# A change to a kernel

A Trainium2 kernel in Tile for eight cores. Each change is traced through the code before it is run; then its result is given, and at the end why.

## The inputs

From the reference program:

~~~python
kernel_name = 'mk_hybrid_d1_jaxref_r4_f223ac'
~~~

The reference program's inputs, by name, type and shape, before any split over the cores:

~~~text
L0_attn_a_hidden_states: bfloat16 [4, 512, 512]
L0_attn_a_Wq: bfloat16 [512, 512]
L0_attn_a_bq: bfloat16 [512]
L0_attn_a_Wk: bfloat16 [512, 512]
L0_attn_a_bk: bfloat16 [512]
L0_attn_a_Wv: bfloat16 [512, 512]
L0_attn_a_bv: bfloat16 [512]
L0_attn_a_Wo: bfloat16 [512, 512]
L0_attn_a_bo: bfloat16 [512]
L0_attn_a_truth_gate: bfloat16 [1]
L0_attn_a_balance_gate: bfloat16 [1]
L0_attn_a_order_gate: bfloat16 [1]
L0_attn_a_justice_gate: bfloat16 [1]
L0_attn_a_harmony_gate: bfloat16 [1]
L0_attn_b_in_proj_w: bfloat16 [1024, 512]
L0_attn_b_gate_proj_w: bfloat16 [1024, 512]
L0_attn_b_out_proj_w: bfloat16 [512, 1024]
L0_attn_b_conv_w: bfloat16 [1024, 4]
L0_attn_b_conv_b: bfloat16 [1024]
L0_attn_b_dt_w: bfloat16 [16, 64]
L0_attn_b_dt_b: bfloat16 [16]
L0_attn_b_A_log: bfloat16 [16, 64]
L0_attn_b_Bp: bfloat16 [16, 64]
L0_attn_b_Cp: bfloat16 [16, 64]
L0_attn_b_Dp: bfloat16 [16, 64]
L0_ffn_gate_w: bfloat16 [512, 1536]
L0_ffn_up_w: bfloat16 [512, 1536]
L0_ffn_down_w: bfloat16 [1536, 512]
L0_ffn_gate_scale: bfloat16 [1536]
L0_ffn_up_scale: bfloat16 [1536]
L0_ffn_down_scale: bfloat16 [512]
~~~

## The kernel

This version passes the check below.

~~~python
import numpy as np
import concourse.bass as bass
from concourse import mybir
from concourse.masks import make_identity
BF = mybir.dt.bfloat16
F32 = mybir.dt.float32
U16 = mybir.dt.uint16
AF = mybir.ActivationFunctionType
ALU = mybir.AluOpType
AX = mybir.AxisListType
PAIR = ("core_a", "core_b")
ALL8 = ("core_a", "core_b", "hbm")
A_ = "L0_attn_a_"
B_ = "L0_attn_b_"
F_ = "L0_ffn_"
def input_shard_spec():
    return {
        A_ + "hidden_states": (PAIR, None, None),
        A_ + "Wq": (PAIR, "hbm"),
        A_ + "Wk": (PAIR, "hbm"),
        A_ + "Wv": (PAIR, "hbm"),
        A_ + "Wo": (PAIR, "hbm"),
        B_ + "in_proj_w": (ALL8, None),
        B_ + "gate_proj_w": (ALL8, None),
        B_ + "out_proj_w": (None, ALL8),
        F_ + "gate_w": (PAIR, "hbm"),
        F_ + "up_w": (PAIR, "hbm"),
        F_ + "down_w": (PAIR, "hbm"),
        F_ + "down_scale": ("hbm",),
    }
def kernel(tc, ins, outs):
    nc = tc.nc
    v, s, gp, pe, sy = nc.vector, nc.scalar, nc.gpsimd, nc.tensor, nc.sync
    out = outs[0][:, :, :].flatten_outer_dims()
    x = ins[A_ + "hidden_states"]
    prev = np.zeros((8, 8), np.float32)
    for r in range(1, 8, 2):
        prev[r, r - 1] = 1.0
    prev_t = nc.inline_tensor(prev, name="prev_onehot")
    pid_sy = sy.partition_id()
    pid_pe = pe.partition_id()
    h_sy = sy.snap(pid_sy % 2)
    w_off = pe.snap((pid_pe % 2) * 1024)
    v_off = pe.snap((pid_pe % 2) * 2)
    a_off = pe.snap((pid_pe // 2) * 1024 + (pid_pe % 2) * 256)
    with tc.sbuf_pool(name="sb", bufs=1) as sb, tc.sbuf_pool(name="wk", bufs=3) as wk, tc.psum_pool(
        name="ps", bufs=2
    ) as ps:
        ap_cm = tc.sbuf_pool(name="ap", bufs=1)
        ap = ap_cm.__enter__()
        TAGS = {"s": 3, "st": 2, "g": 3}
        def bank(shape, dt=F32, tag="g"):
            return ps.tile(shape, dt, name="bk_" + tag, tag=tag, bufs=TAGS[tag])
        qkv = ("k", "q", "v")
        wraw = {}
        for n in qkv:
            wraw[n] = ap.tile([128, 256], BF, name="wraw_" + n)
        xt = [ap.tile([128, 512], BF, name=f"x{t}") for t in range(2)]
        x23 = ap.tile([128, 2, 512], BF, name="x23")
        xt = [xt[0][:], xt[1][:], x23[:, 0, :], x23[:, 1, :]]
        gates = ap.tile([128, 2], BF, name="gates")
        wraw["wo"] = ap.tile([128, 256], BF, name="wraw_wo")
        fraw = ap.tile([128, 3, 768], BF, name="fraw")
        s.dma_start(out=wraw["k"][:], in_=ins[A_ + "Wk"][:, :])
        s.dma_start(out=wraw["q"][:], in_=ins[A_ + "Wq"][:, :])
        for t in range(2):
            sy.dma_start(out=xt[t], in_=x[0, 128 * t : 128 * t + 128, :])
        sy.dma_start(out=x23[:], in_=x[0, 256:512, :].rearrange("(t p) d -> p t d", p=128))
        prm = ap.tile([4, 128], BF, name="prm")
        prmv = ap.tile([4, 128], BF, name="prmv")
        v1 = lambda n: ins[n][:].rearrange("(t p) -> t p", p=128)
        v2 = lambda n: ins[n][:, :].flatten().rearrange("(t p) -> t p", p=128)
        sy.dma_start(out=gates[:, 0:1], in_=ins[A_ + "order_gate"][:].partition_broadcast(128))
        sy.dma_start(out=gates[:, 1:2], in_=ins[A_ + "justice_gate"][:].partition_broadcast(128))
        sy.dma_start(out=prm[2:4, :], in_=v1(A_ + "bk")[bass.ds(h_sy * 2, 2), :])
        sy.dma_start(out=prm[0:2, :], in_=v1(A_ + "bq")[bass.ds(h_sy * 2, 2), :])
        sy.dma_start(out=wraw["v"][:], in_=ins[A_ + "Wv"][:, :])
        sy.dma_start(out=wraw["wo"][:], in_=ins[A_ + "Wo"][:, :])
        sy.dma_start(out=fraw[:, 1, :], in_=ins[F_ + "up_w"][:, :])
        sy.dma_start(out=fraw[:, 0, :], in_=ins[F_ + "gate_w"][:, :])
        sy.dma_start(
            out=fraw[:, 2, :].rearrange("p (t c) -> p t c", t=3),
            in_=ins[F_ + "down_w"][:, :].rearrange("(t p) c -> p t c", p=128),
        )
        sy.dma_start(out=prmv[:], in_=v1(A_ + "bv"))
        dsb = ap.tile([128, 256], BF, name="dsb")
        sy.dma_start(out=dsb[:], in_=ins[F_ + "down_scale"][:].partition_broadcast(128))
        mraw = ap.tile([128, 3, 512], BF, name="mraw")
        sy.dma_start(out=mraw[:, 0, :], in_=ins[B_ + "in_proj_w"][:, :])
        sy.dma_start(out=mraw[:, 1, :], in_=ins[B_ + "gate_proj_w"][:, :])
        sy.dma_start(
            out=mraw[:, 2, :].rearrange("p (t c) -> p t c", t=4),
            in_=ins[B_ + "out_proj_w"][:, :].rearrange("(t p) c -> p t c", p=128),
        )
        cwr = ap.tile([8, 128, 4], BF, name="cwr")
        sy.dma_start(out=cwr[:], in_=ins[B_ + "conv_w"][:, :].rearrange("(t p) k -> t p k", p=128))
        prm2 = ap.tile([72, 128], BF, name="prm2")
        sy.dma_start(out=prm2[0:8, :], in_=v1(B_ + "conv_b"))
        for i, n in enumerate(("A_log", "Bp", "Cp", "Dp", "dt_w")):
            sy.dma_start(out=prm2[8 + 8 * i : 16 + 8 * i, :], in_=v2(B_ + n))
        sy.dma_start(out=prm2[48:60, :], in_=v1(F_ + "gate_scale"))
        sy.dma_start(out=prm2[60:72, :], in_=v1(F_ + "up_scale"))
        xo = ap.tile([128, 2, 512], BF, name="xo")
        sy.dma_start(
            out=xo[:], in_=x[0, bass.ds(h_sy * 256, 256), :].rearrange("(t p) d -> p t d", p=128)
        )
        bob = ap.tile([128, 512], BF, name="bob")
        sy.dma_start(out=bob[:], in_=ins[A_ + "bo"][:].partition_broadcast(128))
        dtb0 = ap.tile([16, 1], BF, name="dtb0")
        sy.dma_start(out=dtb0[:], in_=ins[B_ + "dt_b"][:].unsqueeze(1))
        oneh = sb.tile([128, 8], F32, name="oneh")
        sy.dma_start(out=oneh[:], in_=prev_t[bass.ds(pid_sy, 1), :].to_broadcast([128, 8]))
        cc_tiles = {}
        sizes = dict(k=256, q=256, v=256, wo=256, gu=1536, dn=768, mam=1536, halo=12)
        for nm, f in sizes.items():
            cc_tiles[nm] = (ap if f == 256 else sb).tile([128, 8, f], BF, name="r_" + nm)
        cc_tiles["st"] = sb.tile([128, 8, 8], F32, name="r_st")
        cc_tiles["f0"] = sb.tile([128, 8, 512], BF, name="r_f0")
        cc_tiles["f1"] = sb.tile([128, 8, 512], BF, name="r_f1")
        cc_tiles["a0"] = cc_tiles["f0"]
        cc_tiles["a1"] = cc_tiles["f1"]
        for h in range(2):
            cc_tiles[f"g{h}"] = cc_tiles["f1"][:].rearrange("p (a r) f -> p a (r f)", a=2)[:, h, :].rearrange(
                "p (r f) -> p r f", r=8
            )
        order = list(cc_tiles)
        with tc.collective(
            replica_groups=[list(range(8))], shared_outs=[cc_tiles[n][:] for n in order if n not in ("a0", "a1", "g0", "g1")], sems=len(order)
        ) as cc, tc.manual_schedule(
            engines={
                mybir.EngineType.PE,
                mybir.EngineType.Activation,
                mybir.EngineType.DVE,
                mybir.EngineType.Pool,
            }
        ):
            sem = dict(zip(order, cc.sems))
            def share(nm, src):
                inc = cc.remote_dma_broadcast_einops(
                    cc_tiles[nm][:], src, remote_sem=sem[nm], repeat="R p f -> S p R f"
                )
                cc.wait_inc(sem[nm], inc, acquire=[cc_tiles[nm][:]])
                return cc_tiles[nm][:]
            idn = sb.tile([128, 128], BF, name="idn")
            make_identity(nc, idn[:])
            mhalf = sb.tile([128, 2], F32, name="mhalf")
            gp.memset(mhalf[:], -0.5)
            x1 = sb.tile([128, 2, 512], F32, name="x1")
            pos = x1[:, 0, :]
            gp.iota(pos, pattern=[[1, 512]], base=0, channel_multiplier=0, allow_small_or_imprecise_dtypes=True)
            warm = sb.tile([128, 1], F32, name="warm")
            v.memset(warm[:], 0.0)
            s.activation(warm[:], warm[:], AF.Exp)
            wz = sb.tile([128, 512], BF, name="wz")
            v.memset(wz[:], 0.0)
            def warm_pe(n, tag="g"):
                p = bank([128, 512], tag=tag)
                for _ in range(n):
                    pe.matmul(p[:], lhsT=wz[:, 0:128], rhs=wz[:, 0:512], start=True, stop=True)
            pz = bank([128, 512])
            pe.matmul(pz[:, 0:128], lhsT=wz[:, bass.ds(v_off, 128)], rhs=wz[:, 0:128], start=True, stop=True)
            warm_pe(5)
            mx = ap.tile([128, 8, 128], BF, name="mx")
            v.memset(mx[:], 0.0)
            VA = ap.tile([128, 4, 8, 33], BF, name="VA")
            post = ap.tile([128, 4], F32, name="post")
            gp.iota(post[:], pattern=[[128, 4]], base=0, channel_multiplier=1, allow_small_or_imprecise_dtypes=True)
            eob = ap.tile([128, 4], F32, name="eob")
            mk = ap.tile([128, 2], F32, name="mk")
            me = ap.tile([128, 2], F32, name="me")
            mk4 = ap.tile([128, 4], F32, name="mk4")
            for j in range(2):
                v.tensor_reduce(
                    mk[:, j : j + 1], idn[:].rearrange("p (a b c) -> p a b c", a=2, b=2)[:, :, j, :], op=ALU.add, axis=AX.XY
                )
                v.reduce_sum(mk4[:, 2 * j : 2 * j + 2], idn[:, 64 * j : 64 * j + 64].rearrange("p (i c) -> p i c", i=2), axis=AX.X)
                v.reduce_sum(me[:, j : j + 1], idn[:, 32 * (1 - j) : 128 : 64], axis=AX.X)
            def ln_stats(tiles):
                n = len(tiles)
                st = wk.tile([128, n, 6], F32, name="ln_st")
                ag = wk.tile([128, n, 2], F32, name="ln_ag")
                rs = wk.tile([128, n], F32, name="ln_rs")
                for i, t in enumerate(tiles):
                    v.bn_stats(st[:, i, :], t)
                    v.bn_aggr(ag[:, i, :], st[:, i, :])
                v.tensor_scalar(rs[:], ag[:, :, 1], 1e-5, None, op0=ALU.add)
                gp.tensor_tensor(rs[:], rs[:], mhalf[:, 0:n], op=ALU.pow)
                return ag, rs
            def ln_apply(dst, src, sc, i=0):
                ag, rs = sc
                v.tensor_scalar(dst, src, ag[:, i, 0:1], rs[:, i : i + 1], op0=ALU.subtract, op1=ALU.mult)
            def transpose4(dst, src, evac, tag="g"):
                p = bank([128, 4, 128], BF, tag=tag)
                for k in range(4):
                    pe.transpose(p[:, k, :], src(k), idn[:])
                evac(dst, p[:])
            W = {}
            wts = {}
            def att_w(n):
                wt = ap.tile([128, 2, 128], BF, name="wt_" + n)
                p = bank([128, 2, 128], BF, tag="st")
                for j in range(2):
                    pe.transpose(p[:, j, :], wraw[n][:, 128 * j : 128 * j + 128], idn[:])
                s.copy(wt[:], p[:])
                wts[n] = wt
            def att_send(n):
                W[n] = share(n, wts[n][:].rearrange("p b c -> p (b c)"))
            ff_t = ap.tile([128, 3, 768], BF, name="ff_t")
            mgs = {}
            def quant_a(i, e=v):
                e16 = wk.tile([128, 768], U16, name="e16", bufs=1)
                mgs[i] = mg = wk.tile([128, 768], BF, name="mg", bufs=3)
                v.tensor_single_scalar(e16[:], fraw[:, i, :].bitcast(U16), 0x7F80, op=ALU.bitwise_and)
                e.tensor_scalar(mg[:], e16[:].bitcast(BF), 2.0**-6, 1.5 * 2.0**20, op0=ALU.max, op1=ALU.mult)
            def quant_b(i, e):
                sm = wk.tile([128, 768], F32, name="smag", bufs=2)
                e.tensor_tensor(sm[:], fraw[:, i, :], mgs[i][:], op=ALU.add)
                e.tensor_tensor(ff_t[:, i, :], sm[:], mgs[i][:], op=ALU.subtract)
            xT = ap.tile([128, 4, 512], BF, name="xT")
            xn = [wk.tile([128, 512], BF, name="xn", bufs=4) for _ in range(4)]
            def xt_tile(t):
                transpose4(
                    xT[:, :, 128 * t : 128 * t + 128],
                    lambda k: xn[t][:, 128 * k : 128 * k + 128],
                    v.tensor_copy if t % 2 else s.copy,
                )
            cst = sb.tile([128, 2], F32, name="cst")
            isq = 1.0 / np.sqrt(32.0)
            sig = sb.tile([128, 2], F32, name="sig")
            pq = ap.tile([128, 8], F32, name="pq")
            ob = ap.tile([128, 512], BF, name="ob")
            bqs = ap.tile([128, 2], F32, name="bqs")
            kb = ap.tile([128, 2, 2], F32, name="kb")
            qb = ap.tile([128, 4, 2], F32, name="qb")
            qsc = ap.tile([128, 4], F32, name="qsc")
            bq, bk, bv = pq[:, 0:2], pq[:, 2:4], pq[:, 4:8]
            def consts():
                v.tensor_scalar(
                    cst[:, 1:2], sig[:, 1:2], float(-0.05 * isq), float(0.95 * isq), op0=ALU.mult, op1=ALU.add
                )
                v.tensor_scalar(bqs[:], bq, cst[:, 1:2], None, op0=ALU.mult)
                v.tensor_scalar(qsc[:], mk4[:], cst[:, 1:2], None, op0=ALU.mult)
                v.tensor_tensor(
                    qb[:],
                    bqs[:].unsqueeze(1).to_broadcast([128, 4, 2]),
                    mk4[:].unsqueeze(2).to_broadcast([128, 4, 2]),
                    op=ALU.mult,
                )
            def consts2():
                v.tensor_scalar(
                    cst[:, 0:1], sig[:, 0:1], 0.5 * 0.05 / 512, 0.5 * 0.05 / 512, op0=ALU.mult, op1=ALU.add
                )
                v.tensor_scalar(ob[:], pos, cst[:, 0:1], None, op0=ALU.mult)
            QA = [[ap.tile([128, 512], BF, name=f"QA{g}{j}") for j in range(4)] for g in range(2)]
            KA = [[ap.tile([128, 512], BF, name=f"KA{g}{j}") for j in range(2)] for g in range(2)]
            att = [ap.tile([128, 2, 256], BF, name=f"att{q}") for q in range(2)]
            QTS = (0, 2, 1, 3)
            def evac2(es, dst, g, cs, p, sc, bi):
                for j in range(len(es)):
                    o, b, c = dst[g][j][:, cs], bi[:, j, g : g + 1], sc[:, j : j + 1]
                    if es[j] is s:
                        s.activation(o, p, AF.Identity, bias=b, scale=c)
                    else:
                        v.tensor_scalar(o, p, c, b, op0=ALU.mult, op1=ALU.add)
            def k_evac(es, g, cs, p):
                evac2(es, KA, g, cs, p, mk, kb)
            def q_evac(es, g, cs, p):
                evac2(es, QA, g, cs, p, qsc, qb)
            def proj(n, g, cs, tag, evac, e):
                p = bank([128, cs.stop - cs.start], tag=tag)
                for k in range(4):
                    o = 512 * g + 128 * k
                    lhs = W[n].rearrange("p r f -> p (r f)")[:, o : o + 1152][:, bass.ds(w_off, 128)]
                    pe.matmul(p[:], lhsT=lhs, rhs=xT[:, k, cs], start=k == 0, stop=k == 3)
                evac(e, g, cs, p[:])
            C0, C1, CA = slice(0, 256), slice(256, 512), slice(0, 512)
            att_w("k")
            att_send("k")
            warm_pe(2)
            att_w("q")
            l01 = ln_stats([xt[i] for i in range(2)])
            att_send("q")
            warm_pe(4)
            l23 = ln_stats([xt[i] for i in range(2, 4)])
            for t in range(2):
                ln_apply(xn[t][:], xt[t], l01, t)
            for t in range(2):
                xt_tile(t)
            p = bank([128, 8], BF)
            pe.transpose(p[:, 0:4], prm[0:4, :], idn[0:4, 0:4])
            s.activation(sig[:], gates[:], AF.Tanh, scale=0.5)
            s.copy(pq[:, 0:4], p[:, 0:4])
            for t in range(2, 4):
                ln_apply(xn[t][:], xt[t], l23, t - 2)
            for j in range(2):
                v.scalar_tensor_tensor(
                    kb[:, j, :], bk, mk[:, j : j + 1], me[:, j : j + 1].to_broadcast([128, 2]), op0=ALU.mult, op1=ALU.subtract
                )
            proj("k", 0, C0, "st", k_evac, (s, v))
            att_w("v")
            att_send("v")
            for t in range(2, 4):
                xt_tile(t)
            consts()
            proj("q", 0, C0, "s", q_evac, (s, v, s, v))
            proj("k", 0, C1, "st", k_evac, (s, v))
            consts2()
            att_w("wo")
            att_send("wo")
            s.activation(eob[:], post[:], AF.Exp, scale=cst[:, 0:1])
            def proj_v(t):
                p = bank([128, 256])
                for k in range(4):
                    pe.matmul(
                        p[:].rearrange("p (m c) -> p m c", m=2),
                        lhsT=xT[:, k, 128 * t : 128 * t + 128],
                        rhs=W["v"].rearrange("p (m h) f -> p m (h f)", h=2)[
                            :, bass.ds(v_off, 2), 128 * k : 128 * k + 128
                        ],
                        start=k == 0,
                        stop=k == 3,
                    )
                s.mul(VA[:, t, :, 0:32], p[:].rearrange("p (h d) -> p h d", d=32), eob[:, t : t + 1])
            MC = (32, 0, 96, 64)
            ptn, pos_, pts = {}, {}, {}
            def head(n):
                u, i = divmod(n, 4)
                q = QTS[u // 2]
                return u, i, slice(128 * q, 128 * q + 128), u % 2, i % 2
            def S(n):
                u, i, qs, g, j = head(n)
                ban = bank([128, 512], tag="s")
                pe.matmul(ban[:], lhsT=QA[g][i][:, qs], rhs=KA[g][j][:], start=True, stop=True)
                junk = wk.tile([128, 512], BF, name="junk", bufs=3)
                v.tensor_tensor_reduce(
                    junk[:], ban[:], ob[:], 1.0, -3.0e38, ALU.add, ALU.max, accum_out=mx[:, u, MC[i] : MC[i] + 1]
                )
            def N(u):
                ptn[u] = bank([128, 128], BF)
                pe.transpose(ptn[u][:], mx[:, u, :], idn[:])
            def M(n):
                u, i, qs, g, j = head(n)
                m = slice(MC[i], MC[i] + 1)
                s.copy(QA[g][i][m, qs], ptn[u][m, :])
            def T(n):
                u, i, qs, g, j = head(n)
                ban = bank([128, 4, 128], tag="st")
                for k in range(4):
                    pe.matmul(
                        ban[:, k, :], lhsT=KA[g][j][:, 128 * k : 128 * k + 128], rhs=QA[g][i][:, qs],
                        start=True, stop=True,
                    )
                pts[n] = wk.tile([128, 4, 128], BF, name="pt", bufs=5)
                s.activation(pts[n][:], ban[:], AF.Exp)
            def P(n):
                u, i, qs, g, j = head(n)
                if i == 0:
                    pos_[u] = bank([128, 4, 33])
                po = pos_[u]
                for k in range(4):
                    pe.matmul(
                        po[:, i, :], lhsT=pts[n][:, k, :], rhs=VA[:, k, 4 * g + i, :], start=k == 0, stop=k == 3
                    )
                if i == 3:
                    rc = wk.tile([128, 4], F32, name="rc")
                    v.reciprocal(rc[:], po[:, :, 32])
                    v.tensor_tensor(
                        att[u // 4][:, (u // 2) % 2, 128 * g : 128 * g + 128].rearrange("p (h d) -> p h d", d=32),
                        po[:, :, 0:32],
                        rc[:].unsqueeze(2).to_broadcast([128, 4, 32]),
                        op=ALU.mult,
                    )
            mm_t = ap.tile([128, 3, 512], BF, name="mm_t")
            def mam_w(i):
                p = bank([128, 4, 128], BF)
                for k in range(4):
                    pe.transpose(p[:, k, :], mraw[:, i, 128 * k : 128 * k + 128], idn[:])
                if i < 2:
                    s.copy(mm_t[:, i, :], p[:].rearrange("p k c -> p (k c)"))
                else:
                    s.mul(mm_t[:, i, :], p[:].rearrange("p k c -> p (k c)"), 0.5)
            def quant_gu():
                for i in (1, 0):
                    quant_a(i)
                for i in (1, 0):
                    quant_b(i, gp)
            def quant_dn():
                quant_a(2, gp)
                quant_b(2, gp)
                gp.tensor_tensor(
                    ff_t[:, 2, :].rearrange("p (t c) -> p t c", t=3),
                    ff_t[:, 2, :].rearrange("p (t c) -> p t c", t=3),
                    dsb[:].unsqueeze(1).to_broadcast([128, 3, 256]),
                    op=ALU.mult,
                )
            WO = W["wo"].rearrange("p (m h) (b c) -> p m h b c", h=2, b=2)
            pp = sb.tile([128, 112], F32, name="pp")
            def params():
                p = bank([128, 112], BF)
                pe.transpose(p[:, 0:72], prm2[:], idn[0:72, 0:72])
                for k in range(4):
                    pe.transpose(p[:, 72 + 8 * k : 80 + 8 * k], cwr[:, :, k], idn[0:8, 0:8])
                pe.transpose(p[:, 104:108], prmv[:], idn[0:4, 0:4])
                s.copy(pp[:, 0:108], p[:, 0:108])
            cb, bpT, cpT, dpT, dtwT = pp[:, 0:8], pp[:, 16:24], pp[:, 24:32], pp[:, 32:40], pp[:, 40:48]
            gsT, usT, bv = pp[:, 48:60], pp[:, 60:72], pp[:, 104:108]
            cw = pp[:, 72:104].rearrange("p (k t) -> p k t", k=4)
            xb = ap.tile([128, 2, 512], F32, name="xb")
            acf = sb.tile([128, 8], F32, name="acf")
            bc = sb.tile([128, 8], F32, name="bc")
            dtb = sb.tile([16, 1], F32, name="dtb")
            dtw = sb.tile([128, 128], BF, name="dtw")
            hsel = sb.tile([16, 16, 64], BF, name="hsel")
            hself = hsel[:].rearrange("p h c -> p (h c)")
            dg = sb.tile([128, 8, 4, 128], BF, name="dg")
            def params2():
                s.activation(acf[:], pp[:, 8:16], AF.Exp)
                gp.tensor_scalar(acf[:], acf[:], -1.0, None, op0=ALU.mult)
                gp.tensor_tensor(bc[:], bpT, cpT, op=ALU.mult)
                gp.tensor_copy(dtb[:], dtb0[:])
                gp.memset(dtw[:], 0.0)
                gp.tensor_copy(dtw[0:64, 0:127:18], dtwT[0:64, :])
                gp.tensor_copy(dtw[64:128, 1:128:18], dtwT[64:128, :])
                gp.tensor_copy(hsel[:], idn[0:16, 0:16].unsqueeze(2).to_broadcast([16, 16, 64]))
            def diag(t):
                gp.tensor_tensor(
                    dg[:, t],
                    idn[:].unsqueeze(1).to_broadcast([128, 4, 128]),
                    cw[:, :, t : t + 1].to_broadcast([128, 4, 128]),
                    op=ALU.mult,
                )
            fT = sb.tile([128, 4, 256], BF, name="fT")
            hT = sb.tile([128, 12, 256], BF, name="hT")
            lns = {}
            def ln_a(key, src):
                lns[key] = ln_stats([src])
            def ln_b(key, src, dst, evac, tag="g"):
                xn_ = wk.tile([128, 512], BF, name="xn", bufs=4)
                ln_apply(xn_[:], src, lns[key])
                transpose4(dst, lambda k: xn_[:, 128 * k : 128 * k + 128], evac, tag=tag)
            def GU(q, i, tag):
                cs = slice(128 * q, 128 * q + 128)
                h, c = i // 6, 128 * (i % 6)
                p = bank([128, 2, 128], tag=tag)
                for w in range(2):
                    for k in range(4):
                        pe.matmul(
                            p[:, w, :], lhsT=FWg[:, 2 * k + h, w, c : c + 128], rhs=fT[:, k, cs],
                            start=k == 0, stop=k == 3,
                        )
                gl = wk.tile([128, 128], BF, name="gl", bufs=4)
                s.activation(gl[:], p[:, 0, :], AF.Silu, scale=gsT[:, i : i + 1])
                v.scalar_tensor_tensor(
                    hT[:, i, cs], p[:, 1, :], usT[:, i : i + 1], gl[:], op0=ALU.mult, op1=ALU.mult
                )
            def D(q, tag):
                p = bank([128, 512], tag=tag)
                for i in range(12):
                    pe.matmul(
                        p[:].rearrange("p (h c) -> p h c", h=2),
                        lhsT=hT[:, i, 128 * q : 128 * q + 128],
                        rhs=DW[:, i // 3, :, i % 3, :],
                        start=i == 0,
                        stop=i == 11,
                    )
                return p
            aT = ap.tile([128, 4, 256], BF, name="aT")
            def oproj_t(q):
                cs = slice(128 * q, 128 * q + 128)
                p = bank([128, 4, 128], BF)
                for k in range(4):
                    o = 512 * (k // 2) + 128 * (k % 2)
                    src = AR[q].rearrange("p r f -> p (r f)")[:, o : o + 3456][:, bass.ds(a_off, 128)]
                    pe.transpose(p[:, k, :], src, idn[:])
                for k in range(4):
                    if k < 2:
                        s.activation(aT[:, k, cs], p[:, k, :], AF.Identity, bias=bv[:, k : k + 1])
                    else:
                        v.tensor_scalar(aT[:, k, cs], p[:, k, :], bv[:, k : k + 1], None, op0=ALU.add)
            def oproj_m(q):
                cs = slice(128 * q, 128 * q + 128)
                p = bank([128, 512])
                for k in range(4):
                    pe.matmul(
                        p[:].rearrange("p (m c) -> p m c", m=4),
                        lhsT=aT[:, k, cs],
                        rhs=WO[:, :, k // 2, k % 2, :],
                        start=k == 0,
                        stop=k == 3,
                    )
                v.tensor_tensor(x1[:, q, :], p[:], xb[:, q, :], op=ALU.add)
                ln_a(("f", q), x1[:, q, :])
            def silu_load():
                s.activation(warm[:], warm[:], AF.Silu)
            LAG = 7
            AR = [None, None]
            for n in range(32 + LAG + 2):
                if n < 32:
                    S(n)
                if n == 0:
                    quant_gu()
                    FWg = share("gu", ff_t[:, 0:2, :].rearrange("p a b -> p (a b)")).rearrange(
                        "p r (a b) -> p r a b", a=2
                    )
                    proj("k", 1, CA, "st", k_evac, (s, s))
                if n == 1:
                    proj("q", 1, CA, "st", q_evac, (s, s, s, s))
                    gp.tensor_copy(VA[:, :, :, 32], eob[:].unsqueeze(2).to_broadcast([128, 4, 8]))
                    quant_dn()
                    DW = share("dn", ff_t[:, 2, :]).rearrange("p (g h) (t c) -> p g h t c", h=2, t=3)
                    gp.tensor_tensor(xb[:], xo[:], bob[:].unsqueeze(1).to_broadcast([128, 2, 512]), op=ALU.add)
                if n == 2:
                    proj("q", 0, C1, "st", q_evac, (s, s, s, s))
                if 3 <= n < 7:
                    proj_v(n - 3)
                if n % 4 == 2 and 6 <= n < 38:
                    N(n // 4 - 1)
                if n == 9:
                    params()
                    params2()
                if 0 <= n - LAG - 2 < 32:
                    P(n - LAG - 2)
                if n - LAG - 2 == 15:
                    AR[0] = share("a0", att[0][:].rearrange("p a b -> p (a b)"))
                    for t in range(8):
                        diag(t)
                if 0 <= n - LAG + 1 < 32:
                    M(n - LAG + 1)
                if 0 <= n - LAG < 32:
                    T(n - LAG)
                if n == 32:
                    oproj_t(0)
                if n == 34:
                    oproj_m(0)
            silu_load()
            AR[1] = share("a1", att[1][:].rearrange("p a b -> p (a b)"))
            for i in range(3):
                mam_w(i)
            MW = share("mam", mm_t[:].rearrange("p a b -> p (a b)")).rearrange("p r (a k c) -> p r a k c", a=3, k=4)
            warm_pe(3)
            ln_b(("f", 0), x1[:, 0, :], fT[:, :, 0:128], s.copy)
            warm_pe(3)
            for i in range(6):
                GU(0, i, "s")
            oproj_t(1)
            for i in range(6, 8):
                GU(0, i, "s")
            oproj_m(1)
            for i in range(8, 12):
                GU(0, i, "s")
            x2 = sb.tile([128, 2, 512], F32, name="x2")
            pd0 = D(0, "g")
            ln_b(("f", 1), x1[:, 1, :], fT[:, :, 128:256], s.copy)
            v.tensor_tensor(x2[:, 0, :], pd0[:], x1[:, 0, :], op=ALU.add)
            ln_a(("m", 0), x2[:, 0, :])
            for i in range(6):
                GU(1, i, "s")
            ap_cm.__exit__(None, None, None)
            mp_cm = tc.sbuf_pool(name="mp", bufs=1, reuse_waits="tile")
            mp = mp_cm.__enter__()
            mT = mp.tile([128, 4, 259], BF, name="mT")
            pr = mp.tile([128, 8, 260], BF, name="pr")
            X = mp.tile([128, 8, 256], BF, name="X")
            tg = mp.tile([128, 8, 256], BF, name="tg")
            def inproj(q, t):
                p = bank([128, 128], tag="s")
                o = 3 + 128 * q
                for k in range(4):
                    pe.matmul(p[:], lhsT=MW[:, t, 0, k, :], rhs=mT[:, k, o : o + 128], start=k == 0, stop=k == 3)
                (s.copy if q == 0 else v.tensor_copy)(pr[:, t, o : o + 128], p[:])
            def gate(q, t):
                p = bank([128, 128], tag="s")
                o = 3 + 128 * q
                for k in range(4):
                    pe.matmul(p[:], lhsT=MW[:, t, 1, k, :], rhs=mT[:, k, o : o + 128], start=k == 0, stop=k == 3)
                s.activation(tg[:, t, 128 * q : 128 * q + 128], p[:], AF.Tanh, scale=0.5)
            ln_b(("m", 0), x2[:, 0, :], mT[:, :, 3:131], s.copy)
            for i in range(6, 12):
                GU(1, i, "s")
            pd1 = D(1, "g")
            v.tensor_tensor(x2[:, 1, :], pd1[:], x1[:, 1, :], op=ALU.add)
            ln_a(("m", 1), x2[:, 1, :])
            for t in range(8):
                inproj(0, t)
                if t >= 2:
                    gate(0, t - 2)
            ln_b(("m", 1), x2[:, 1, :], mT[:, :, 131:259], s.copy)
            hl = mp.tile([128, 4, 3], BF, name="hl")
            gp.tensor_copy(hl[:], mT[:, :, 256:259])
            HL = share("halo", hl[:].rearrange("p k c -> p (k c)"))
            for t in (6, 7):
                gate(0, t)
            for t in range(8):
                inproj(1, t)
            hm = mp.tile([128, 8, 12], F32, name="hm")
            v.tensor_tensor(hm[:], HL, oneh[:].unsqueeze(2).to_broadcast([128, 8, 12]), op=ALU.mult)
            hr = mp.tile([128, 12], F32, name="hr")
            v.reduce_sum(hr[:], hm[:].rearrange("p r f -> p f r"), axis=AX.X)
            mH = mp.tile([128, 4, 3], BF, name="mH")
            v.tensor_copy(mH[:], hr[:].rearrange("p (k c) -> p k c", k=4))
            for t in range(8):
                gate(1, t)
            ph = bank([128, 8, 3])
            for t in range(8):
                for k in range(4):
                    pe.matmul(ph[:, t, :], lhsT=MW[:, t, 0, k, :], rhs=mH[:, k, :], start=k == 0, stop=k == 3)
            v.tensor_copy(pr[:, :, 0:3], ph[:])
            v.tensor_scalar(
                tg[:].rearrange("p a b -> p (a b)"), tg[:].rearrange("p a b -> p (a b)"), 1.0, None, op0=ALU.add
            )
            pd = bank([16, 256])
            XD = mp.tile([128, 8, 256], BF, name="XD")
            for t in range(8):
                p = bank([128, 256], tag="s")
                for k in range(4):
                    pe.matmul(p[:], lhsT=dg[:, t, k, :], rhs=pr[:, t, k : k + 256], start=k == 0, stop=k == 3)
                s.activation(X[:, t, :], p[:], AF.Silu, bias=cb[:, t : t + 1])
                v.scalar_tensor_tensor(
                    XD[:, t, :], X[:, t, :], dpT[:, t : t + 1], tg[:, t, :], op0=ALU.mult, op1=ALU.mult
                )
                if t in (3, 5):
                    for j in (t - 3, t - 2):
                        pe.matmul(
                            pd[:], lhsT=dtw[:, 16 * j : 16 * j + 16], rhs=X[:, j, :], start=j == 0, stop=False
                        )
            for t in range(4, 8):
                pe.matmul(pd[:], lhsT=dtw[:, 16 * t : 16 * t + 16], rhs=X[:, t, :], start=False, stop=t == 7)
            zr = mp.tile([16, 256], BF, name="zr")
            gp.memset(zr[:], 0.0)
            sp = mp.tile([16, 2, 256], BF, name="sp")
            s.activation(sp[:, 0, :], pd[:], AF.Softplus, bias=dtb[:])
            v.tensor_tensor_scan(sp[:, 1, :], sp[:, 0, :], zr[:], 0.0, op0=ALU.add, op1=ALU.add)
            dec = mp.tile([128, 8, 256], F32, name="dec")
            pcm = mp.tile([128, 8, 256], BF, name="pcm")
            GP = mp.tile([128, 8, 256], BF, name="GP")
            cT = mp.tile([128, 8, 256], BF, name="cT")
            s1 = mp.tile([128, 8, 256], BF, name="s1")
            fs = mp.tile([128, 8], F32, name="fs")
            po_ = [bank([128, 512]) for _ in range(2)]
            wout = lambda t: MW[:, t, 2, :, :].rearrange("p k c -> p (k c)")
            def out_mm(src, t, start=False):
                for q in range(2):
                    pe.matmul(
                        po_[q][:], lhsT=src[:, t, 128 * q : 128 * q + 128], rhs=wout(t), start=start, stop=False
                    )
            for t in range(4):
                out_mm(XD, t, t == 0)
            def mix(t):
                v.tensor_tensor(cT[:, t, :], s1[:, t, :], tg[:, t, :], op=ALU.mult)
            for t in range(8):
                p = bank([128, 2, 256], tag="s")
                for c in range(2):
                    pe.matmul(
                        p[:, c, :], lhsT=hself[:, 128 * t : 128 * t + 128], rhs=sp[:, c, :], start=True, stop=True
                    )
                if t < 4:
                    out_mm(XD, 4 + t)
                s.activation(dec[:, t, :], p[:, 0, :], AF.Exp, scale=acf[:, t : t + 1])
                s.activation(pcm[:, t, :], p[:, 1, :], AF.Exp, scale=acf[:, t : t + 1])
                drv = mp.tile([128, 256], F32, name="drv", bufs=3)
                v.scalar_tensor_tensor(drv[:], p[:, 0, :], bc[:, t : t + 1], X[:, t, :], op0=ALU.mult, op1=ALU.mult)
                if t >= 1:
                    mix(t - 1)
                v.tensor_tensor_scan(s1[:, t, :], dec[:, t, :], drv[:], 0.0, op0=ALU.mult, op1=ALU.add)
                gp.tensor_tensor(GP[:, t, :], pcm[:, t, :], tg[:, t, :], op=ALU.mult)
                if t >= 3:
                    out_mm(cT, t - 3)
            v.tensor_copy(fs[:], s1[:, :, 255])
            FS = share("st", fs[:])
            mix(7)
            for t in range(5, 8):
                out_mm(cT, t)
            sm8 = mp.tile([128, 8, 8], F32, name="sm8")
            v.tensor_tensor(sm8[:], FS, oneh[:].unsqueeze(2).to_broadcast([128, 8, 8]), op=ALU.mult)
            si = mp.tile([128, 8], F32, name="si")
            v.reduce_sum(si[:], sm8[:].rearrange("p r f -> p f r"), axis=AX.X)
            for t in range(8):
                if t % 3 == 1:
                    s.mul(GP[:, t, :], GP[:, t, :], si[:, t : t + 1])
                else:
                    v.tensor_scalar(GP[:, t, :], GP[:, t, :], si[:, t : t + 1], None, op0=ALU.mult)
            silu_load()
            x3 = mp.tile([128, 2, 512], F32, name="x3")
            def fix(q):
                for t in range(8):
                    pe.matmul(
                        po_[q][:], lhsT=GP[:, t, 128 * q : 128 * q + 128], rhs=wout(t), start=False, stop=t == 7
                    )
                v.tensor_tensor(x3[:, q, :], po_[q][:], x2[:, q, :], op=ALU.add)
            fix(0)
            ln_a(("h", 0), x3[:, 0, :])
            fix(1)
            warm_pe(4)
            ln_b(("h", 0), x3[:, 0, :], fT[:, :, 0:128], s.copy)
            ln_a(("h", 1), x3[:, 1, :])
            fin = [mp.tile([128, 512], BF, name=f"fin{q}") for q in range(2)]
            ov = out.rearrange("(r q p) d -> q p r d", r=8, q=2)
            for q in range(2):
                for i in range(12):
                    if q == 0 and i == 3:
                        ln_b(("h", 1), x3[:, 1, :], fT[:, :, 128:256], s.copy)
                    GU(q, i, "s")
                if q == 0:
                    p = D(q, "g")
                    v.tensor_tensor(fin[q][:], p[:], x3[:, q, :], op=ALU.add)
                    R = share("f0", fin[q][:])
                    for c in range(2):
                        sy.dma_start(out=ov[q, :, 4 * c : 4 * c + 4, :], in_=R[:, 4 * c : 4 * c + 4, :])
                    continue
                for h in range(2):
                    p = bank([128, 256], tag="g")
                    hs = slice(256 * h, 256 * h + 256)
                    for i in range(12):
                        pe.matmul(
                            p[:], lhsT=hT[:, i, 128 * q : 128 * q + 128], rhs=DW[:, i // 3, h, i % 3, :],
                            start=i == 0, stop=i == 11,
                        )
                    fh = mp.tile([128, 256], BF, name=f"fin1{h}")
                    v.tensor_tensor(fh[:], p[:], x3[:, q, hs], op=ALU.add)
                    R = share(f"g{h}", fh[:])
                    (sy if h == 0 else s).dma_start(out=ov[q, :, :, hs], in_=R)
            mp_cm.__exit__(None, None, None)
~~~

## The check

Each version is built for the chip and then run in the instruction-level simulator with its race detector on. The run must end, and the outputs must be finite and agree with the reference within bounds. A version can fail by a data race, a semaphore race, a deadlock, NaN or inf, wrong values, a read of memory that it has not written, or a refusal by the build. The simulator fills memory that was never written with NaN and refuses most reads of bytes that still belong to an earlier tile. Tile gives a tile its slot at its first write; tiles of one tag take their slots in the order in which the code first writes them, while other ready work may be reordered; a deadlock over slots is found when the kernel is built. The race detector takes semaphore waits and drains, with what follows from them, as order. Queue order serves between TensorE's matmuls and transposes, except in the row-tile case below; on another engine it does not order a compute instruction's write after an earlier compute instruction's read, whatever the distance. It also counts as data races, when nothing orders them, two engines on one PSUM bank and 32-partition quadrant, reads included; two matmuls from different row tiles of one tiling mode into one bank and quadrant; and two Pool instructions in which different Q7 cores both read or both write the same 16 partitions, the cores being counted from each operand's start partition. A wait on an engine's compute instruction covers its earlier compute instructions. Most reads of SBUF or PSUM bytes last written under another tensor's name are refused, padding included.

## Change 1, to the kernel above

~~~diff
--- before.py
+++ after.py
@@ -159,7 +159,7 @@
                     pe.matmul(p[:], lhsT=wz[:, 0:128], rhs=wz[:, 0:512], start=True, stop=True)
             pz = bank([128, 512])
             pe.matmul(pz[:, 0:128], lhsT=wz[:, bass.ds(v_off, 128)], rhs=wz[:, 0:128], start=True, stop=True)
-            warm_pe(5)
+            warm_pe(3)
             mx = ap.tile([128, 8, 128], BF, name="mx")
             v.memset(mx[:], 0.0)
             VA = ap.tile([128, 4, 8, 33], BF, name="VA")
@@ -231,28 +231,19 @@
             ob = ap.tile([128, 512], BF, name="ob")
             bqs = ap.tile([128, 2], F32, name="bqs")
             kb = ap.tile([128, 2, 2], F32, name="kb")
-            qb = ap.tile([128, 4, 2], F32, name="qb")
-            qsc = ap.tile([128, 4], F32, name="qsc")
             bq, bk, bv = pq[:, 0:2], pq[:, 2:4], pq[:, 4:8]
             def consts():
                 v.tensor_scalar(
                     cst[:, 1:2], sig[:, 1:2], float(-0.05 * isq), float(0.95 * isq), op0=ALU.mult, op1=ALU.add
                 )
                 v.tensor_scalar(bqs[:], bq, cst[:, 1:2], None, op0=ALU.mult)
-                v.tensor_scalar(qsc[:], mk4[:], cst[:, 1:2], None, op0=ALU.mult)
-                v.tensor_tensor(
-                    qb[:],
-                    bqs[:].unsqueeze(1).to_broadcast([128, 4, 2]),
-                    mk4[:].unsqueeze(2).to_broadcast([128, 4, 2]),
-                    op=ALU.mult,
-                )
-            def consts2():
-                v.tensor_scalar(
+                gp.tensor_scalar(
                     cst[:, 0:1], sig[:, 0:1], 0.5 * 0.05 / 512, 0.5 * 0.05 / 512, op0=ALU.mult, op1=ALU.add
                 )
-                v.tensor_scalar(ob[:], pos, cst[:, 0:1], None, op0=ALU.mult)
+                gp.tensor_scalar(ob[:], pos, cst[:, 0:1], None, op0=ALU.mult)
             QA = [[ap.tile([128, 512], BF, name=f"QA{g}{j}") for j in range(4)] for g in range(2)]
             KA = [[ap.tile([128, 512], BF, name=f"KA{g}{j}") for j in range(2)] for g in range(2)]
+            QP = [ap.tile([128, 512], BF, name=f"QP{g}") for g in range(2)]
             att = [ap.tile([128, 2, 256], BF, name=f"att{q}") for q in range(2)]
             QTS = (0, 2, 1, 3)
             def evac2(es, dst, g, cs, p, sc, bi):
@@ -265,7 +256,9 @@
             def k_evac(es, g, cs, p):
                 evac2(es, KA, g, cs, p, mk, kb)
             def q_evac(es, g, cs, p):
-                evac2(es, QA, g, cs, p, qsc, qb)
+                s.activation(QP[g][:, cs], p, AF.Identity, bias=bqs[:, g : g + 1], scale=cst[:, 1:2])
+            def q_mask(g, i, cs):
+                v.tensor_scalar(QA[g][i][:, cs], QP[g][:, cs], mk4[:, i : i + 1], None, op0=ALU.mult)
             def proj(n, g, cs, tag, evac, e):
                 p = bank([128, cs.stop - cs.start], tag=tag)
                 for k in range(4):
@@ -282,29 +275,31 @@
             att_send("q")
             warm_pe(4)
             l23 = ln_stats([xt[i] for i in range(2, 4)])
-            for t in range(2):
-                ln_apply(xn[t][:], xt[t], l01, t)
+            for t in range(4):
+                ln_apply(xn[t][:], xt[t], (l01, l23)[t // 2], t % 2)
             for t in range(2):
                 xt_tile(t)
             p = bank([128, 8], BF)
             pe.transpose(p[:, 0:4], prm[0:4, :], idn[0:4, 0:4])
             s.activation(sig[:], gates[:], AF.Tanh, scale=0.5)
             s.copy(pq[:, 0:4], p[:, 0:4])
-            for t in range(2, 4):
-                ln_apply(xn[t][:], xt[t], l23, t - 2)
-            for j in range(2):
-                v.scalar_tensor_tensor(
-                    kb[:, j, :], bk, mk[:, j : j + 1], me[:, j : j + 1].to_broadcast([128, 2]), op0=ALU.mult, op1=ALU.subtract
-                )
-            proj("k", 0, C0, "st", k_evac, (s, v))
-            att_w("v")
-            att_send("v")
+            gp.tensor_tensor(
+                kb[:],
+                mk[:].unsqueeze(2).to_broadcast([128, 2, 2]),
+                bk.unsqueeze(1).to_broadcast([128, 2, 2]),
+                op=ALU.mult,
+            )
+            gp.tensor_tensor(kb[:], kb[:], me[:].unsqueeze(2).to_broadcast([128, 2, 2]), op=ALU.subtract)
             for t in range(2, 4):
                 xt_tile(t)
             consts()
-            proj("q", 0, C0, "s", q_evac, (s, v, s, v))
+            proj("k", 0, C0, "st", k_evac, (s, v))
             proj("k", 0, C1, "st", k_evac, (s, v))
-            consts2()
+            proj("q", 0, C0, "s", q_evac, None)
+            for i in range(4):
+                q_mask(0, i, C0)
+            att_w("v")
+            att_send("v")
             att_w("wo")
             att_send("wo")
             s.activation(eob[:], post[:], AF.Exp, scale=cst[:, 0:1])
@@ -341,7 +336,7 @@
             def M(n):
                 u, i, qs, g, j = head(n)
                 m = slice(MC[i], MC[i] + 1)
-                s.copy(QA[g][i][m, qs], ptn[u][m, :])
+                (v.tensor_copy if n >= 22 else s.copy)(QA[g][i][m, qs], ptn[u][m, :])
             def T(n):
                 u, i, qs, g, j = head(n)
                 ban = bank([128, 4, 128], tag="st")
@@ -375,10 +370,7 @@
                 p = bank([128, 4, 128], BF)
                 for k in range(4):
                     pe.transpose(p[:, k, :], mraw[:, i, 128 * k : 128 * k + 128], idn[:])
-                if i < 2:
-                    s.copy(mm_t[:, i, :], p[:].rearrange("p k c -> p (k c)"))
-                else:
-                    s.mul(mm_t[:, i, :], p[:].rearrange("p k c -> p (k c)"), 0.5)
+                v.tensor_scalar(mm_t[:, i, :], p[:].rearrange("p k c -> p (k c)"), 0.5 if i == 2 else 1.0, None, op0=ALU.mult)
             def quant_gu():
                 for i in (1, 0):
                     quant_a(i)
@@ -434,10 +426,21 @@
             lns = {}
             def ln_a(key, src):
                 lns[key] = ln_stats([src])
-            def ln_b(key, src, dst, evac, tag="g"):
-                xn_ = wk.tile([128, 512], BF, name="xn", bufs=4)
-                ln_apply(xn_[:], src, lns[key])
-                transpose4(dst, lambda k: xn_[:, 128 * k : 128 * k + 128], evac, tag=tag)
+            def ln_x(key, src):
+                lns[key] = (lns[key], wk.tile([128, 512], BF, name="xn", bufs=4))
+                (ag, rs), xn_ = lns[key]
+                for h in range(2):
+                    hs = slice(256 * h, 256 * h + 256)
+                    v.tensor_scalar(
+                        xn_[:, hs], src[:, hs], ag[:, 0, 0:1], rs[:, 0:1], op0=ALU.subtract, op1=ALU.mult
+                    )
+            def ln_t(key, dst, es=None):
+                xn_ = lns[key][1]
+                p = bank([128, 4, 128], BF)
+                for k in range(4):
+                    pe.transpose(p[:, k, :], xn_[:, 128 * k : 128 * k + 128], idn[:])
+                for h in range(2):
+                    (es or (s.copy, v.tensor_copy))[h](dst[:, 2 * h : 2 * h + 2, :], p[:, 2 * h : 2 * h + 2, :])
             def GU(q, i, tag):
                 cs = slice(128 * q, 128 * q + 128)
                 h, c = i // 6, 128 * (i % 6)
@@ -453,9 +456,11 @@
                 v.scalar_tensor_tensor(
                     hT[:, i, cs], p[:, 1, :], usT[:, i : i + 1], gl[:], op0=ALU.mult, op1=ALU.mult
                 )
-            def D(q, tag):
-                p = bank([128, 512], tag=tag)
+            def D(q, mid=None):
+                p = bank([128, 512])
                 for i in range(12):
+                    if i == 7 and mid:
+                        mid()
                     pe.matmul(
                         p[:].rearrange("p (h c) -> p h c", h=2),
                         lhsT=hT[:, i, 128 * q : 128 * q + 128],
@@ -504,13 +509,17 @@
                     )
                     proj("k", 1, CA, "st", k_evac, (s, s))
                 if n == 1:
-                    proj("q", 1, CA, "st", q_evac, (s, s, s, s))
+                    proj("q", 1, CA, "st", q_evac, None)
+                    for i in range(4):
+                        q_mask(1, i, CA)
                     gp.tensor_copy(VA[:, :, :, 32], eob[:].unsqueeze(2).to_broadcast([128, 4, 8]))
                     quant_dn()
                     DW = share("dn", ff_t[:, 2, :]).rearrange("p (g h) (t c) -> p g h t c", h=2, t=3)
                     gp.tensor_tensor(xb[:], xo[:], bob[:].unsqueeze(1).to_broadcast([128, 2, 512]), op=ALU.add)
                 if n == 2:
-                    proj("q", 0, C1, "st", q_evac, (s, s, s, s))
+                    proj("q", 0, C1, "st", q_evac, None)
+                    for i in range(4):
+                        q_mask(0, i, C1)
                 if 3 <= n < 7:
                     proj_v(n - 3)
                 if n % 4 == 2 and 6 <= n < 38:
@@ -518,12 +527,13 @@
                 if n == 9:
                     params()
                     params2()
+                if n == 38:
+                    ln_x(("f", 0), x1[:, 0, :])
+                    ln_t(("f", 0), fT[:, :, 0:128], (v.tensor_copy, v.tensor_copy))
                 if 0 <= n - LAG - 2 < 32:
                     P(n - LAG - 2)
                 if n - LAG - 2 == 15:
                     AR[0] = share("a0", att[0][:].rearrange("p a b -> p (a b)"))
-                    for t in range(8):
-                        diag(t)
                 if 0 <= n - LAG + 1 < 32:
                     M(n - LAG + 1)
                 if 0 <= n - LAG < 32:
@@ -534,26 +544,25 @@
                     oproj_m(0)
             silu_load()
             AR[1] = share("a1", att[1][:].rearrange("p a b -> p (a b)"))
-            for i in range(3):
-                mam_w(i)
+            for t in range(3):
+                diag(t)
             MW = share("mam", mm_t[:].rearrange("p a b -> p (a b)")).rearrange("p r (a k c) -> p r a k c", a=3, k=4)
-            warm_pe(3)
-            ln_b(("f", 0), x1[:, 0, :], fT[:, :, 0:128], s.copy)
-            warm_pe(3)
-            for i in range(6):
+            for i in range(12):
                 GU(0, i, "s")
-            oproj_t(1)
-            for i in range(6, 8):
-                GU(0, i, "s")
-            oproj_m(1)
-            for i in range(8, 12):
-                GU(0, i, "s")
+                if i in (0, 1, 2):
+                    mam_w(i)
+                if i == 5:
+                    oproj_t(1)
+                if i == 7:
+                    oproj_m(1)
+            for t in range(3, 8):
+                diag(t)
             x2 = sb.tile([128, 2, 512], F32, name="x2")
-            pd0 = D(0, "g")
-            ln_b(("f", 1), x1[:, 1, :], fT[:, :, 128:256], s.copy)
+            ln_x(("f", 1), x1[:, 1, :])
+            pd0 = D(0, lambda: ln_t(("f", 1), fT[:, :, 128:256]))
             v.tensor_tensor(x2[:, 0, :], pd0[:], x1[:, 0, :], op=ALU.add)
             ln_a(("m", 0), x2[:, 0, :])
-            for i in range(6):
+            for i in range(3):
                 GU(1, i, "s")
             ap_cm.__exit__(None, None, None)
             mp_cm = tc.sbuf_pool(name="mp", bufs=1, reuse_waits="tile")
@@ -574,17 +583,18 @@
                 for k in range(4):
                     pe.matmul(p[:], lhsT=MW[:, t, 1, k, :], rhs=mT[:, k, o : o + 128], start=k == 0, stop=k == 3)
                 s.activation(tg[:, t, 128 * q : 128 * q + 128], p[:], AF.Tanh, scale=0.5)
-            ln_b(("m", 0), x2[:, 0, :], mT[:, :, 3:131], s.copy)
-            for i in range(6, 12):
+            ln_x(("m", 0), x2[:, 0, :])
+            for i in range(3, 12):
                 GU(1, i, "s")
-            pd1 = D(1, "g")
+            pd1 = D(1, lambda: ln_t(("m", 0), mT[:, :, 3:131]))
             v.tensor_tensor(x2[:, 1, :], pd1[:], x1[:, 1, :], op=ALU.add)
             ln_a(("m", 1), x2[:, 1, :])
+            ln_x(("m", 1), x2[:, 1, :])
             for t in range(8):
                 inproj(0, t)
                 if t >= 2:
                     gate(0, t - 2)
-            ln_b(("m", 1), x2[:, 1, :], mT[:, :, 131:259], s.copy)
+            ln_t(("m", 1), mT[:, :, 131:259])
             hl = mp.tile([128, 4, 3], BF, name="hl")
             gp.tensor_copy(hl[:], mT[:, :, 256:259])
             HL = share("halo", hl[:].rearrange("p k c -> p (k c)"))
@@ -598,13 +608,15 @@
             v.reduce_sum(hr[:], hm[:].rearrange("p r f -> p f r"), axis=AX.X)
             mH = mp.tile([128, 4, 3], BF, name="mH")
             v.tensor_copy(mH[:], hr[:].rearrange("p (k c) -> p k c", k=4))
-            for t in range(8):
+            for t in range(6):
                 gate(1, t)
             ph = bank([128, 8, 3])
             for t in range(8):
                 for k in range(4):
                     pe.matmul(ph[:, t, :], lhsT=MW[:, t, 0, k, :], rhs=mH[:, k, :], start=k == 0, stop=k == 3)
             v.tensor_copy(pr[:, :, 0:3], ph[:])
+            for t in (6, 7):
+                gate(1, t)
             v.tensor_scalar(
                 tg[:].rearrange("p a b -> p (a b)"), tg[:].rearrange("p a b -> p (a b)"), 1.0, None, op0=ALU.add
             )
@@ -646,7 +658,7 @@
             for t in range(4):
                 out_mm(XD, t, t == 0)
             def mix(t):
-                v.tensor_tensor(cT[:, t, :], s1[:, t, :], tg[:, t, :], op=ALU.mult)
+                (gp if t in (1, 3, 5) else v).tensor_tensor(cT[:, t, :], s1[:, t, :], tg[:, t, :], op=ALU.mult)
             for t in range(8):
                 p = bank([128, 2, 256], tag="s")
                 for c in range(2):
@@ -689,19 +701,19 @@
                 v.tensor_tensor(x3[:, q, :], po_[q][:], x2[:, q, :], op=ALU.add)
             fix(0)
             ln_a(("h", 0), x3[:, 0, :])
+            ln_x(("h", 0), x3[:, 0, :])
             fix(1)
-            warm_pe(4)
-            ln_b(("h", 0), x3[:, 0, :], fT[:, :, 0:128], s.copy)
             ln_a(("h", 1), x3[:, 1, :])
+            ln_t(("h", 0), fT[:, :, 0:128])
             fin = [mp.tile([128, 512], BF, name=f"fin{q}") for q in range(2)]
             ov = out.rearrange("(r q p) d -> q p r d", r=8, q=2)
             for q in range(2):
                 for i in range(12):
+                    GU(q, i, "s")
                     if q == 0 and i == 3:
-                        ln_b(("h", 1), x3[:, 1, :], fT[:, :, 128:256], s.copy)
-                    GU(q, i, "s")
+                        ln_x(("h", 1), x3[:, 1, :])
                 if q == 0:
-                    p = D(q, "g")
+                    p = D(q, lambda: ln_t(("h", 1), fT[:, :, 128:256]))
                     v.tensor_tensor(fin[q][:], p[:], x3[:, q, :], op=ALU.add)
                     R = share("f0", fin[q][:])
                     for c in range(2):
~~~

### Trace

1. The diff, hunk by hunk.
 - Start: `warm_pe(5)` becomes 3; tag "g".
 - `qb`, `qsc` and `consts2` go; `cst[:, 0:1]` and `ob` move to Pool; `QP` (2 tiles, 1024 B each) is added; `q_evac` writes `QP`, and `q_mask` writes `QA`.
 - Attention head: all four `ln_apply` come first, `kb` is built on Pool, and `proj` "k", "k", "q" precede `att_w("v")`/`att_send("v")`; tags "st", "s", "g".
 - `M` uses DVE from n = 22.
 - `mam_w` evacuates `mm_t` on DVE.
 - `ln_b` splits into `ln_x` (tag "xn") and `ln_t` (tag "g"); `D` takes a callback at i = 7.
 - The n = 1 and n = 2 trips gain `q_mask`; n = 38 gains `ln_x`/`ln_t` for f0; the `diag` calls leave n = 24.
 - After the loop: `mam_w` moves into the GU(0) loop, `diag(0..2)` takes its old place, and `diag(3..7)` follows the GU loop.
 - Later: ln halves are re-placed, GU(1) is split 3/9, `gate(1, 6..7)` comes after `ph`, `mix` is on Pool for t = 1, 3, 5, and the tail is re-ordered.

2. Space, since `QP` adds 2048 B. Per partition, rounded to 32 B:
 - sb: `gu` 24576, `dn` 12288, `mam` 24576, `f0` and `f1` 16384, `dg` 8192, `hT` 6144, `x1` and `x2` 8192, `fT` 2048, `hsel` 2048, the rest about 2688. Sum 107136.
 - wk: xn 4096, e16 1536, mg 4608, smag 6144, junk 3072, pt 5120, gl 1024, small 480. Sum 26080.
 - ap: 75456 before, less 64, plus 2048. Sum 77440.
 The total is 210656. The Trainium skill gives about 208 KiB usable, so about 2 KiB remain. The `mp` tiles, about 55 KiB, fit in the room of `ap`. Tight, yet inside.

3. Does `QP` give the same queries? The old value was `p*(mk4*c) + bqs*mk4`. The new one is `QP = p*c + bqs`, rounded to bf16, then multiplied by `mk4`. The columns of `mk4` are row sums of 32-column blocks of `idn`, thus 0 or 1. One rounding to bf16, then an exact product: equal up to rounding.

4. Is each `QA` slice ready before its `S`? S(0..3) has u = 0, g = 0, q = 0, columns 0:128, inside C0, which is masked before the loop. S(4) has g = 1, masked in trip n = 1. S(8) has q = `QTS[1]` = 2, columns 256:384, masked in trip n = 2. `M` writes its row into `QA` only from n = 6, after the masks. In order.

5. `kb` on Pool: `mk[j]*bk[g] - me[j]` in layout [j, g], the old formula. All operands are in SBUF, so the rule that GpSimd cannot touch PSUM is kept. The second instruction works in place on the same partitions, hence on the same cores. `ob` reads `pos`, which is `x1[:, 0, :]` filled by `iota`; `x1` is overwritten only in `oproj_m(0)`, and Tile tracks that.

6. PSUM slots with the new order. Tag "st" has 2: the two "k" projections take them, and `att_w("v")` takes the first again once `k_evac` of C0 has read it on ACT and DVE. Those evacuations need only `kb`, `mk` and PE work earlier in every queue. No cycle shows.

7. Do the halves of `ln_t` collide? `s.copy` and `v.tensor_copy` read one bank in the same quadrants. Both read one tile `p`, and Tile serializes two engines on one bank within a tensor; `k_evac` with `(s, v)` leans on the same ordering. Inside `D` the accumulating bank and the bank of `ln_t` are separate tiles of "g", two of three slots.

8. The `mam` weights. The code after the loop now reads in this order:
 `for t in range(3): diag(t)`
 `MW = share("mam", mm_t[:].rearrange("p a b -> p (a b)"))...`
 `for i in range(12): GU(0, i, "s")`, with `if i in (0, 1, 2): mam_w(i)`.
 Who writes `mm_t` before the share? The only writer anywhere is `v.tensor_scalar(mm_t[:, i, :], ...)` inside `mam_w`. `mam_w` is only called in this GU loop; the removed lines `for i in range(3): mam_w(i)` were the calls that stood ahead of the share. The attention loop does not call it.

9. Could the share be deferred until after the writes? `share` calls `cc.remote_dma_broadcast_einops(cc_tiles[nm][:], src, ...)` at once, and then `cc.wait_inc`. Dependencies follow the traced order: the broadcast is a reader of `mm_t` with no earlier writer, so the later `mam_w` writes become write-after-read against it. Nothing makes the broadcast wait for the data.

10. What do those bytes hold? `mm_t` has 3*512*2 = 3072 B per partition in `ap`, all three i slices unwritten at that point. A tile gets its slot at its first write, and this tile has had none when the broadcast names it. So it is either refused as a read of an unwritten tile, or NaN fill is sent into `cc_tiles["mam"]` on all eight cores and read by `inproj`, `gate` and `out_mm`. The read precedes any NaN downstream, and it is the same on every core and every schedule.

11. The remaining places. `M` on DVE copies one partition from `ptn` (PSUM) into `QA`, legal for DVE. `diag` reads `pp` from `params()` at n = 9, and the convolution that reads `dg` comes long after. `ln_x` before `ln_t` holds for f0, f1, m0, m1, h0 and h1. `tg` gets its `+1` after `gate(1, 7)`. `mix` on Pool for t = 1, 3, 5 reads SBUF only, and `out_mm(cT, t - 3)` follows two trips later.

12. Weighing: the one fault found is step 8, the share of `mm_t` ahead of its only writers. It needs no race to appear. The forecast is a failure by a read of never-written memory; NaN in an output would only be its consequence.

Verdict before the run: it reads memory that it has not written, or goes out of bounds (chance of passing: 3 in 100).

### Result

The version read memory that it had not written, or went out of bounds.

~~~text
concourse.bass_interp.WorkerFailure: Worker process crashed during simulation: 1 (exit code 1), 2 (exit code 1), 3 (exit code 1), 4 (exit code 1), 5 (exit code 1), 6 (exit code 1), 7 (exit code 1), 8 (exit code 1)
Worker 1 raised RuntimeError: Attempt to read data for sbuf tensor mm_t_357 (id: 86) accessed memory that's uninitialized
(The other workers' errors are in this exception's `raised`, and on stderr.)
~~~

## Trying a fix

Step 8 found this fault: `mm_t_357` in worker 1's message is the `mm_t` tile that `share("mam", ...)` reads before any `mam_w(i)`. The repair must place the share after `mam_w(2)`; inside the loop at `i == 2` keeps the interleaving with `GU`.

~~~diff
--- before.py
+++ after.py
@@ -547,9 +547,10 @@
             for t in range(3):
                 diag(t)
-            MW = share("mam", mm_t[:].rearrange("p a b -> p (a b)")).rearrange("p r (a k c) -> p r a k c", a=3, k=4)
             for i in range(12):
                 GU(0, i, "s")
                 if i in (0, 1, 2):
                     mam_w(i)
+                if i == 2:
+                    MW = share("mam", mm_t[:].rearrange("p a b -> p (a b)")).rearrange("p r (a k c) -> p r a k c", a=3, k=4)
                 if i == 5:
                     oproj_t(1)
~~~

All three slices of `mm_t` are now written before the broadcast names the tile, so it waits for the DVE writes. `MW` is still set before `inproj` uses it, and no tile or semaphore is added. On Pool the send waits for `mam_w(2)`, which needs no later Pool work, so no cycle arises. The remaining risk is a fault in the reordered tail that the crash hid. Chance of passing: 87 in 100.

The patched version passed the check.

The pass confirms that issuing the share after `mam_w(2)` cures the order; the patched version was not run on a chip. The patch keeps the interleaving of `mam_w` with `GU`, gives up no part of the change and adds no order beyond the data dependence. A share anywhere after `mam_w(2)` and before `ap_cm.__exit__`, which gives up the pool of `mm_t`, would also follow the writes. The other hunks passed together; none was tested alone.

## Why change 1 failed

The rule is the check's: a version can fail by a read of memory that it has not written, a broadcast's read of its source included. Tile orders accesses as traced, and the `cc.wait_inc` in `share` guards the received `cc_tiles["mam"]`, not the source. Before the change, `for i in range(3):` with `mam_w(i)` ahead of the share protected these lines.

A chip would be harmed too (not run): each core would broadcast whatever lay in those bytes, and `inproj`, `gate` and `out_mm` would use it as weights.

The trace in hindsight. Step 8 decided it, and it holds. Step 9 also holds: the broadcast had no earlier writer to wait on.

One detail of step 11 is inexact. `mix(k)` for k = 1, 3, 5 runs in trip k + 1. `out_mm(cT, k)` comes two trips later for k = 1 and 3, but after the loop for k = 5; the order holds all the same.

Step 10 left two outcomes open, a refusal or NaN sent to all cores; the message settles it as the refusal. The patched version keeps the space, slot and Pool changes of steps 2 to 7 and passes, so those doubts close for the simulator. Step 12 named no second fault, and the run showed none.

To carry over. When a change moves the calls that fill a broadcast's source tile, check that every slice that the broadcast reads is written above the line that issues it; the wait inside `share` guards only the destination.
